# A change to a kernel

A Trainium2 kernel in raw Bass. Each change is traced through the code before it is run; then its result is given, and at the end why.

## The inputs

From the reference program:

~~~python
kernel_name = 'mk_conv_preact_d1_conv_nhwc128_6d1b78'
_drawn_inputs = setup_inputs
def setup_inputs(seed: int = 0):
    np.random.seed(seed)
    _w = jnp.asarray
    def _rec_inputs():
        import jax
        import jax.numpy as jnp
        _gk = jax.random.key(seed)
        x = -0.000125 + 0.9999 * jax.random.normal(jax.random.fold_in(_gk, 1), (16, 64, 256, 128), jnp.float32)
        return x
    x = _rec_inputs()
    def _L0_conv_setup():
        import jax, jax.numpy as jnp
        import numpy as np
        NUM_HEAD = 2
        key = jax.random.key(seed)
        k1, k2, k3 = jax.random.split(key, 3)
        B, G, L, C = (16, 64, 256, 128)
        x = jax.random.normal(k1, (B, G, L, C), dtype=jnp.float32)
        W_qkv = jax.random.normal(k2, (3 * C, C), dtype=jnp.float32) * C ** (-0.5)
        b_qkv = jax.random.normal(k3, (3 * C,), dtype=jnp.float32) * 0.02
        return {'x': x, 'W_qkv': W_qkv, 'b_qkv': b_qkv}
    _L0_conv_all = _L0_conv_setup()
    _L0_conv_in = {k: v for k, v in _L0_conv_all.items() if k in ('W_qkv', 'b_qkv', )}
    del _L0_conv_all
    return {
        "x": x,
        "L0_conv_W_qkv": _L0_conv_in["W_qkv"],
        "L0_conv_b_qkv": _L0_conv_in["b_qkv"],
    }
def setup_inputs(seed=0):
    import zlib
    import numpy as np
    out = dict(_drawn_inputs(seed))
    spreads = {}
    factors = {}
    for name, (base, spread) in spreads.items():
        noise = np.random.default_rng([zlib.crc32(name.encode()), seed]).standard_normal(out[name].shape)
        drawn = base * np.exp(spread * noise) if base else spread * noise
        out[name] = jnp.asarray(drawn.astype(out[name].dtype))
    for name, factor in factors.items():
        out[name] = (out[name] * factor).astype(out[name].dtype)
    return out
~~~

## The kernel

This version passes the check below. Lines that stand in the diff are not repeated here, as marked.

~~~python
import math
from contextlib import ExitStack
import concourse.bass as bass
from concourse import mybir
F32 = mybir.dt.float32
F32R = mybir.dt.float32r
F16 = mybir.dt.float16
I32 = mybir.dt.int32
ALU = mybir.AluOpType
ACT = mybir.ActivationFunctionType
AX = mybir.AxisListType
P = 128
UNROLL = 4
P_SCALE = 2.0 ** 15
V_TOP = 2.0 ** 14
EPS = 1e-5
def groupnorm_attention(nc: bass.Bass, x: bass.AP, w: bass.AP, b: bass.AP, out: bass.AP):
    IMAGES, ROWS, TOK, C = x.shape
    HEADS, GROUPS = 2, 32
    HC = C // HEADS
    GC = C // GROUPS
    J = TOK // P
    BLOCKS = IMAGES * ROWS
    LAST = BLOCKS - 1
    SCALE = 1.0 / math.sqrt(C)
    NORM_COUNT = ROWS * TOK * GC
    HALF_COUNT = ROWS * J * GC // 2
    assert C == P and J == 2 and ROWS * J * GC == 512 and BLOCKS % UNROLL == 0
    PAIRS = ROWS // 2
    STATS_FROM = ROWS - UNROLL - GROUPS
    assert STATS_FROM % UNROLL == 0
    LOADS = 8
    LB = ROWS // LOADS
    x_img = x.rearrange("n r (p j) c -> n p r (j c)", j=J)
    out_pairs = out.rearrange("n (k r) (p j) c -> (n k) p r (j c)", r=2, j=J)
    with ExitStack() as ctx:
        def sb(name, shape, dt=F32):
            return ctx.enter_context(nc.sbuf_tensor(name, shape, dt))
        def bank(name):
            return ctx.enter_context(nc.psum_tensor(name, [P, 512], F32))
        def sem(name):
            return ctx.enter_context(nc.semaphore(name))
        image = sb("image", [P, 2, ROWS, J * C])
# ... lines 44 to 70 stand in the diff
        dev = sb("dev", [P, GROUPS, 2])
        wide = sb("wide", [P, 2, GROUPS, GC])
        norm = sb("norm", [P, 2, 2])
        mean_of = sb("mean_of", [P, P])
        var_of = sb("var_of", [P, P])
        xt_bank = bank("xt_bank")
        qk_bank = bank("qk_bank")
        v_bank = bank("v_bank")
        s_bank = [bank(f"s_bank{h}") for h in range(HEADS)]
        t_bank = [bank(f"t_bank{h}") for h in range(HEADS)]
        o_bank = bank("o_bank")
        o_view = o_bank[:, 0:J * HEADS * (HC + 1)].rearrange("p (a c) -> p a c", c=HC + 1)
        loaded = [sem(f"loaded{i}") for i in range(2)]
# ... lines 84 to 90 stand in the diff
        qk_done = sem("qk_done")
        qkhi_done = sem("qkhi_done")
        qklo_done = sem("qklo_done")
        v_done = sem("v_done")
        vhi_done = sem("vhi_done")
        vlo_done = sem("vlo_done")
        s_done = sem("s_done")
        max_done = [sem(f"max_done{h}") for h in range(HEADS)]
        exp_done = [sem(f"exp_done{h}") for h in range(HEADS)]
        t_done = [sem(f"t_done{h}") for h in range(HEADS)]
        phi_done = [sem(f"phi_done{h}") for h in range(HEADS)]
        plo_done = [sem(f"plo_done{h}") for h in range(HEADS)]
# ... lines 103 to 108 stand in the diff
        stat_mm = sem("stat_mm")
        w_loaded = sem("w_loaded")
# ... lines 111 to 117 stand in the diff
        @block.sync
        def _(sp):
            def load_image(img, part, parity):
                rows = slice(part * LB, (part + 1) * LB)
                sp.dma_start(image[:, parity, rows, :], x_img[img, :, rows, :]).then_inc(loaded[parity], 16)
            def refill(g0, row0, parity, k):
                if not known_below(g0, UNROLL):
                    sp.wait_ge(xt_done, g0 + (2 * k + 2 - 4))
                    sp.wait_ge(xb_done, g0 + (2 * k + 2 - 4))
                sp.dma_start(x_ring[:, 2 * k:2 * k + 2, :],
                             image[:, parity, bass.ds(row0 + 2 * k, 2), :]).then_inc(ring_in[k], 16)
            def store(g0, pair0, k):
                sp.wait_ge(y_done, g0 + (2 * k + 2))
                sp.dma_start(out_pairs[bass.ds(pair0 + k, 1)].rearrange("a p r c -> (a p) r c"),
                             y_ring[:, 2 * k:2 * k + 2, :]).then_inc(stored[k], 16)
            sp.dma_start(w_in[:, :, :], w.rearrange("(t d) c -> d t c", d=P)).then_inc(w_loaded, 16)
            for t in range(3):
                sp.dma_start(b_in[:, t:t + 1], b[t * P:(t + 1) * P].rearrange("(d a) -> d a", a=1)).then_inc(w_loaded, 16)
            for part in range(LOADS):
                load_image(0, part, 0)
            def run_image(img, par, is_first, is_last):
                g = img * ROWS
                if is_first:
                    sp.wait_ge(loaded[par], 16 * LOADS)
                    refill(0, 0, par, 0)
                    refill(0, 0, par, 1)
                if not is_last:
                    if not is_first:
                        for k in range(2):
                            sp.wait_ge(ring_in[k], 4 * g)
                    for part in range(LOADS):
                        load_image(img + 1, part, 1 - par)
                with sp.Fori(0, ROWS // UNROLL - 1) as t:
                    for k in range(2):
                        refill(t * UNROLL + g + UNROLL, t * UNROLL + UNROLL, par, k)
                    for k in range(2):
                        store(t * UNROLL + g, t * 2 + img * PAIRS, k)
                if not is_last:
                    for k in range(2):
                        refill(g + ROWS, 0, 1 - par, k)
                for k in range(2):
                    store(g + (ROWS - UNROLL), img * PAIRS + (PAIRS - 2), k)
            run_image(0, 0, True, False)
            with sp.Fori(0, IMAGES // 2 - 1) as q:
                for s in range(2):
                    run_image(q * 2 + (1 + s), 1 - s, False, False)
            run_image(IMAGES - 1, (IMAGES - 1) % 2, False, True)
            for k in range(2):
                sp.wait_ge(stored[k], 16 * BLOCKS // 4)
        def schedule(eng, step):
            def run_image(img, par, first, last):
                g = img * ROWS
                start = 0
                if first:
                    for u in range(UNROLL):
                        step(g, u, par, u, None)
                    start = UNROLL
                with eng.Fori(0, (STATS_FROM - start) // UNROLL) as t:
                    for u in range(UNROLL):
                        step(t * UNROLL + g + start, u, par, None, None)
                with eng.Fori(0, GROUPS // UNROLL) as t:
                    for u in range(UNROLL):
                        step(t * UNROLL + g + STATS_FROM, u, par, None,
                             None if last else ("measure", g, t * UNROLL + u))
                for u in range(UNROLL):
                    step(g + (ROWS - UNROLL), u, par, ROWS - UNROLL + u, None if last else ("finish", img + 1))
            run_image(0, 0, True, False)
            with eng.Fori(0, IMAGES // 2 - 1) as q:
                for s in range(2):
                    run_image(q * 2 + (1 + s), 1 - s, False, False)
            run_image(IMAGES - 1, (IMAGES - 1) % 2, False, True)
        def ahead(base, u, row, par, n):
            if isinstance(base, int) and base + u + n > LAST:
                return None
            return 1 - par if row is not None and row + n >= ROWS else par
        def split(base, v):
            return base + v // UNROLL * UNROLL, v % UNROLL
        @block.tensor
        def _(pe):
            def x_transpose(base, v):
# ... lines 198 to 228 stand in the diff
                if not known_below(base, 1 - v):
                    for h in range(HEADS):
                        pe.wait_ge(exp_done[h], base + v)
                m = v % 2
                for a in range(J):
                    for n, (q, k) in enumerate(((qk_lo, qk_hi), (qk_hi, qk_lo), (qk_hi, qk_hi))):
                        for h in range(HEADS):
                            c = slice(h * HC, (h + 1) * HC)
                            mm = pe.matmul(s_bank[h][:, a * TOK:(a + 1) * TOK], q[c, m, 0, a * P:(a + 1) * P],
                                           k[c, m, 1, :], start=(n == 0), stop=(n == 2))
                mm.then_inc(s_done, 1)
            def p_transpose(base, v, h):
                pe.wait_ge(exp_done[h], base + (v + 1))
                if not known_below(base, 1 - v):
                    pe.wait_ge(plo_done[h], base + v)
                for j in range(J):
                    for a in range(J):
                        mm = pe.transpose(t_bank[h][:, j * TOK + a * P:j * TOK + (a + 1) * P],
                                          prob[:, v % 2, h, a, j * P:(j + 1) * P], ident[:, :])
                mm.then_inc(t_done[h], 1)
            def values(base, v):
                pe.wait_ge(vlo_done, base + (v + 1))
                if not known_below(base, 1 - v):
                    pe.wait_ge(o_done, base + v)
                m = v % 2
                for h in range(HEADS):
                    pe.wait_ge(plo_done[h], base + (v + 1))
                    for a in range(J):
                        for j in range(J):
                            c = slice(j * TOK + a * P, j * TOK + (a + 1) * P)
                            for n, (pp, vv) in enumerate(((p_lo, v_hi), (p_hi, v_lo), (p_hi, v_hi))):
                                mm = pe.matmul(o_view[:, a * HEADS + h, :], pp[:, m, h, c], vv[:, m, j, h, :],
                                               start=(j == 0 and n == 0), stop=(j == J - 1 and n == 2))
                mm.then_inc(pv_done, 1)
            def statistics(n, part):
                if part == 0:
                    pe.wait_ge(stat_step, n + 1)
                    pe.matmul(xt_bank[:, 256:256 + GROUPS], mean_of[:, :], st[:, 0, :],
                              start=True, stop=True).then_inc(stat_mm, 1)
                elif part == 1:
                    pe.wait_ge(stat_step, n + 6)
                    pe.matmul(xt_bank[:, 256:256 + GROUPS], var_of[:, :], st[:, 3, :],
                              start=True, stop=True).then_inc(stat_mm, 1)
                else:
                    pe.wait_ge(stat_step, n + 20)
                    for i in range(2):
                        mm = pe.transpose(xt_bank[:, 256 + i * P:256 + (i + 1) * P],
                                          wide[:, i, :, :].rearrange("p g c -> p (g c)"), ident[:, :])
                    mm.then_inc(stat_mm, 1)
            pe.wait_ge(const_done, 8)
            pe.wait_ge(setup_dve, 9)
            for t in range(3):
                pe.transpose(s_bank[0][:, t * P:(t + 1) * P], w_in[:, t, :], ident[:, :])
            for i in range(2):
                mm = pe.transpose(s_bank[1][:, i * P:(i + 1) * P], spread[:, i, :], ident[:, :])
            mm.then_inc(setup_pe, 1)
# ... lines 285 to 321 stand in the diff
                if not known_below(base, 2 - v):
                    act.wait_ge(s_done, base + (v - 1))
                for t in range(2):
                    ins = act.activation(qk_hi[:, m, t, :], qk_bank[:, t * TOK:(t + 1) * TOK], ACT.Identity,
                                         bias=b_in[:, t:t + 1])
                ins.then_inc(qkhi_done, 1)
            def v_high(base, v):
# ... lines 329 to 337 stand in the diff
                if not known_below(base, 2 - v):
                    act.wait_ge(t_done[h], base + (v - 1))
                for a in range(J):
                    ins = act.activation(prob[:, m, h, a, :], s_bank[h][:, a * TOK:(a + 1) * TOK], ACT.Exp,
                                         bias=neg_max[:, m, h, a:a + 1])
                ins.then_inc(exp_done[h], 1)
            def p_high(base, v, h):
                act.wait_ge(t_done[h], base + (v + 1))
                if not known_below(base, 2 - v):
                    act.wait_ge(pv_done, base + (v - 1))
# ... lines 348 to 355 stand in the diff
                exponent(base, u, 0)
# ... lines 357 to 378 stand in the diff
                for t in range(2):
                    ins = dve.scalar_tensor_tensor(out=qk_lo[:, m, t, :], in0=qk_bank[:, t * TOK:(t + 1) * TOK],
# ... lines 381 to 392 stand in the diff
                    dve.wait_ge(s_done, base + (v + 1))
                dve.tensor_reduce(neg_max[:, m, h, :], s_bank[h][:, :].rearrange("p (a k) -> p a k", a=J),
                                  AX.X, ALU.max, negate=True).then_inc(max_done[h], 1)
            def p_low(base, v, h):
                dve.wait_ge(phi_done[h], base + (v + 1))
                dve.scalar_tensor_tensor(out=p_lo[:, v % 2, h, :], in0=t_bank[h][:, :], scalar=P_SCALE,
                                         in1=p_hi[:, v % 2, h, :], op0=ALU.mult,
                                         op1=ALU.subtract).then_inc(plo_done[h], 1)
            def sums(base, v):
                dve.wait_ge(pv_done, base + (v + 1))
                dve.reciprocal(rsum[:, v % 2, :], o_view[:, :, HC]).then_inc(rsum_done, 1)
            def divide(base, v):
# ... lines 405 to 424 stand in the diff
                    dve.wait_ge(stat_step, at[0])
                if part == 0:
                    dve.wait_ge(bn_done, (images + 1) * GROUPS)
                    chain(dve.tensor_tensor(st[:, 0, :], bn[:, :, 0, 1], bn[:, :, 1, 1], ALU.add))
                    dve.wait_ge(stat_mm, images * 3 + 1)
                    chain(dve.tensor_copy(st[:, 1, :], xt_bank[:, 256:256 + GROUPS]))
                elif part == 1:
                    chain(dve.tensor_tensor(dev[:, :, :], bn[:, :, :, 1],
                                            st[:, 1, :].unsqueeze(2).broadcast_to([P, GROUPS, 2]), ALU.subtract))
                    chain(dve.tensor_tensor(dev[:, :, :], dev[:, :, :], dev[:, :, :], ALU.mult))
# ... lines 435 to 445 stand in the diff
                                            float(0x5F3759DF), ALU.mult, ALU.add))
                    for _ in range(3):
                        chain(dve.tensor_tensor(st[:, 2, :], st[:, 5, :], st[:, 5, :], ALU.mult))
                        chain(dve.scalar_tensor_tensor(out=st[:, 2, :], in0=st[:, 2, :], scalar=-0.5,
                                                       in1=st[:, 4, :], op0=ALU.mult, op1=ALU.mult))
                        chain(dve.scalar_tensor_tensor(out=st[:, 5, :], in0=st[:, 2, :], scalar=1.5,
                                                       in1=st[:, 5, :], op0=ALU.add, op1=ALU.mult))
                    chain(dve.tensor_copy(wide[:, 1, :, :],
                                          st[:, 5, :].unsqueeze(2).broadcast_to([P, GROUPS, GC])))
# ... lines 455 to 460 stand in the diff
                ins.then_inc(setup_dve, 1)
                dve.wait_ge(setup_dve, n[0])
            dve.wait_ge(w_loaded, 64)
            dve.tensor_reduce(v_bound[:, 0:1], w_in[:, 2, :], AX.X, ALU.add, apply_absolute_value=True)\
                .then_inc(setup_dve, 1)
            n[0] += 1
            chain(dve.tensor_scalar(w_in[:, 0, :], w_in[:, 0, :], SCALE, None, ALU.mult))
            chain(dve.tensor_scalar(v_bound[:, 1:2], v_bound[:, 0:1], math.sqrt(NORM_COUNT), 2.0 ** -60,
                                    ALU.mult, ALU.max))
            chain(dve.tensor_scalar(v_bound[:, 2:3].bitcast(I32), v_bound[:, 1:2].bitcast(I32), 0x7F800000, None,
                                    ALU.bitwise_and))
            chain(dve.tensor_scalar(v_bound[:, 2:3], v_bound[:, 2:3], 1.0 / V_TOP, None, ALU.mult))
            chain(dve.reciprocal(v_bound[:, 3:4], v_bound[:, 2:3]))
            chain(dve.tensor_scalar(w_in[:, 2, :], w_in[:, 2, :], v_bound[:, 3:4], None, ALU.mult))
            dve.wait_ge(const_done, 4)
# ... lines 476 to 485 stand in the diff
                chain(dve.tensor_copy(v_bias[:, j, :], s_bank[1][:, P:2 * P]))
            assert n[0] == 15
# ... lines 488 to 502 stand in the diff
                    g = stats[1]
                    if u == 0:
                        dve.wait_ge(loaded[1 - par], (g + ROWS * par) * (16 * LOADS // (2 * ROWS)) + 16 * LOADS)
                    measure(stats[2], 1 - par)
                if not known_below(base, 1 - u):
# ... lines 508 to 531 stand in the diff
                if not known_below(base, 4 - v):
                    pool.wait_ge(y_done, base + (v - 3))
                pool.tensor_tensor(xb_ring[:, m, :], x_ring[:, m, :],
                                   v_bias[:, :, :].rearrange("p j c -> p (j c)"), ALU.add).then_inc(xb_done, 1)
# ... lines 536 to 546 stand in the diff
            pool.memset(var_of[:, :], 1.0 / NORM_COUNT).then_inc(const_done, 1)
            pool.wait_ge(const_done, 3)
            pool.affine_select(out=ident[:, :], in_=ident[:, :], compare_op=ALU.not_equal, fill=1.0, base=0,
                               pattern=[[-1, P]], channel_multiplier=1).then_inc(const_done, 1)
            for m in range(2):
                pool.memset(v_hi[:, m, :, :, HC:HC + 1], 1.0).then_inc(const_done, 1)
                pool.memset(v_lo[:, m, :, :, HC:HC + 1], 0.0).then_inc(const_done, 1)
# ... lines 554 to 567 stand in the diff
def kernel(**inputs):
    import numpy as _np
    import concourse.bacc as _bacc
    from concourse import mybir as _mybir
    from concourse.bass_utils import run_bass_kernel_spmd as _run
    nc = _bacc.Bacc("TRN2", target_bir_lowering=False, num_devices=1)
    arrays, args = {}, []
    for name in _INS:
        a = _np.ascontiguousarray(inputs[name])
        arrays[f"in_{name}_dram"] = a
        args.append(nc.dram_tensor(f"in_{name}_dram", a.shape, _mybir.dt.from_np(a.dtype), kind="ExternalInput").ap())
    shape = inputs["x"].shape
    args.append(nc.dram_tensor("out_0_dram", shape, _mybir.dt.float32, kind="ExternalOutput").ap())
    groupnorm_attention(nc, *args)
    r = _run(nc, [arrays], core_ids=[0])
    return r.results[0]["out_0_dram"]
~~~

## The check

Each version is built for the chip and then run in the instruction-level simulator with its race detector on. The run must end, and the outputs must be finite and agree with the reference within bounds. A version can fail by a data race, a semaphore race, a deadlock, NaN or inf, wrong values, a read of memory that it has not written, or a refusal by the build. The simulator fills memory that was never written with NaN and refuses most reads of bytes that still belong to an earlier tile.

## Change 1, to the kernel above

~~~diff
--- before.py
+++ after.py
@@ -44,27 +44,30 @@
         x_ring = sb("x_ring", [P, 4, J * C])
         xb_ring = sb("xb_ring", [P, 4, J * C])
         y_ring = sb("y_ring", [P, 4, J * C])
-        xn = sb("xn", [P, 2, TOK])
-        xn_hi = sb("xn_hi", [P, 2, TOK], F32R)
-        xn_lo = sb("xn_lo", [P, 2, TOK], F32R)
+        xc_hi = sb("xc_hi", [P, 2, TOK], F32R)
+        xc_lo = sb("xc_lo", [P, 2, TOK], F32R)
         qk_hi = sb("qk_hi", [P, 2, 2, TOK], F32R)
         qk_lo = sb("qk_lo", [P, 2, 2, TOK], F32R)
         prob = sb("prob", [P, 2, HEADS, J, TOK])
         p_hi = sb("p_hi", [P, 2, HEADS, J * TOK], F16)
         p_lo = sb("p_lo", [P, 2, HEADS, J * TOK], F16)
+        v_full = sb("v_full", [P, 2, J, HEADS, HC])
         v_hi = sb("v_hi", [P, 2, J, HEADS, HC + 1], F16)
         v_lo = sb("v_lo", [P, 2, J, HEADS, HC + 1], F16)
         neg_max = sb("neg_max", [P, 2, HEADS, J])
         rsum = sb("rsum", [P, 2, J * HEADS])
-        o_norm = sb("o_norm", [P, 2, J, HEADS, HC])
+        o_norm = sb("o_norm", [P, 2, J * HEADS, HC])
+        o_back = sb("o_back", [P, 2, J * HEADS * HC])
         ident = sb("ident", [P, P])
         w_in = sb("w_in", [P, 3, C])
         b_in = sb("b_in", [P, 3])
-        w_hi = sb("w_hi", [P, 3, C], F32R)
-        w_lo = sb("w_lo", [P, 3, C], F32R)
+        w_t = sb("w_t", [P, 3, C])
+        w_norm = sb("w_norm", [P, 3, C])
+        w_hi = sb("w_hi", [P, 2, 3, C], F32R)
+        w_lo = sb("w_lo", [P, 2, 3, C], F32R)
         v_bound = sb("v_bound", [P, 4])
         spread = sb("spread", [P, 2, P])
-        v_back = sb("v_back", [P, C])
+        v_back = sb("v_back", [P, J, C])
         v_bias = sb("v_bias", [P, J, C])
         bn = sb("bn", [P, GROUPS, 2, 3])
         st = sb("st", [P, 6, GROUPS])
@@ -84,7 +87,6 @@
         ring_in = [sem(f"ring_in{i}") for i in range(2)]
         stored = [sem(f"stored{i}") for i in range(2)]
         xt_done = sem("xt_done")
-        xn_done = sem("xn_done")
         xhi_done = sem("xhi_done")
         xlo_done = sem("xlo_done")
         xb_done = sem("xb_done")
@@ -103,6 +105,7 @@
         pv_done = sem("pv_done")
         rsum_done = sem("rsum_done")
         o_done = sem("o_done")
+        back_done = sem("back_done")
         y_done = sem("y_done")
         bn_done = sem("bn_done")
         stat_step = sem("stat_step")
@@ -111,7 +114,7 @@
         const_done = sem("const_done")
         setup_dve = sem("setup_dve")
         setup_pe = sem("setup_pe")
-        STAT_STEPS = 21
+        STAT_STEPS = 24
         block = ctx.enter_context(nc.Block())
         def known_below(base, n):
             return isinstance(base, int) and base < n
@@ -198,31 +201,31 @@
                 g, m = split(base, v)
                 pe.wait_ge(ring_in[m // 2], 4 * g + 16)
                 if not known_below(base, 1 - v):
-                    pe.wait_ge(xn_done, base + v)
+                    pe.wait_ge(xlo_done, base + v)
                 for j in range(J):
                     mm = pe.transpose(xt_bank[:, j * P:(j + 1) * P], x_ring[:, m, j * C:(j + 1) * C], ident[:, :])
                 mm.then_inc(xt_done, 1)
-            def project_qk(base, v):
+            def project_qk(base, v, par):
                 pe.wait_ge(xlo_done, base + (v + 1))
                 if not known_below(base, 1 - v):
                     pe.wait_ge(qklo_done, base + v)
                 m = v % 2
                 for t in range(2):
                     o = qk_bank[:, t * TOK:(t + 1) * TOK]
-                    pe.matmul(o, w_lo[:, t, :], xn_hi[:, m, :], start=True, stop=False)
-                    pe.matmul(o, w_hi[:, t, :], xn_lo[:, m, :], start=False, stop=False)
-                    mm = pe.matmul(o, w_hi[:, t, :], xn_hi[:, m, :], start=False, stop=True)
+                    pe.matmul(o, w_lo[:, par, t, :], xc_hi[:, m, :], start=True, stop=False)
+                    pe.matmul(o, w_hi[:, par, t, :], xc_lo[:, m, :], start=False, stop=False)
+                    mm = pe.matmul(o, w_hi[:, par, t, :], xc_hi[:, m, :], start=False, stop=True)
                 mm.then_inc(qk_done, 1)
-            def project_v(base, v):
+            def project_v(base, v, par):
                 if not known_below(base, 1 - v):
-                    pe.wait_ge(vlo_done, base + v)
+                    pe.wait_ge(vhi_done, base + v)
                 m = v % 2
                 for j in range(J):
                     o = v_bank[:, j * C:(j + 1) * C]
                     c = slice(j * P, (j + 1) * P)
-                    pe.matmul(o, xn_lo[:, m, c], w_hi[:, 2, :], start=True, stop=False)
-                    pe.matmul(o, xn_hi[:, m, c], w_lo[:, 2, :], start=False, stop=False)
-                    mm = pe.matmul(o, xn_hi[:, m, c], w_hi[:, 2, :], start=False, stop=True)
+                    pe.matmul(o, xc_lo[:, m, c], w_hi[:, par, 2, :], start=True, stop=False)
+                    pe.matmul(o, xc_hi[:, m, c], w_lo[:, par, 2, :], start=False, stop=False)
+                    mm = pe.matmul(o, xc_hi[:, m, c], w_hi[:, par, 2, :], start=False, stop=True)
                 mm.then_inc(v_done, 1)
             def scores(base, v):
                 pe.wait_ge(qklo_done, base + (v + 1))
@@ -285,37 +288,40 @@
             for part in range(3):
                 statistics(0, part)
             pe.wait_ge(stat_step, STAT_STEPS)
-            pe.wait_ge(setup_dve, 13)
             x_transpose(0, 0)
             x_transpose(0, 1)
-            project_qk(0, 0)
-            project_v(0, 0)
+            project_qk(0, 0, 0)
+            project_v(0, 0, 0)
             def step(base, u, par, row, stats):
                 scores(base, u)
-                if ahead(base, u, row, par, 1) is not None:
-                    project_qk(base, u + 1)
+                if stats is not None and stats[0] == "finish" and u < 3:
+                    pe.wait_ge(xlo_done, base + (u + 2))
+                    statistics(stats[1] * STAT_STEPS, u)
+                    pe.wait_ge(stat_step, stats[1] * STAT_STEPS + (2, 8, 21)[u])
+                if ahead(base, u, row, par, 2) is not None:
+                    x_transpose(base, u + 2)
+                nxt = ahead(base, u, row, par, 1)
+                if nxt is not None:
+                    if stats is not None and stats[0] == "finish" and u == 3:
+                        pe.wait_ge(stat_step, (stats[1] + 1) * STAT_STEPS)
+                    project_qk(base, u + 1, nxt)
                 if not known_below(base, 1 - u):
                     values(base, u - 1)
-                if ahead(base, u, row, par, 1) is not None:
-                    project_v(base, u + 1)
+                if nxt is not None:
+                    project_v(base, u + 1, nxt)
                 p_transpose(base, u, 0)
-                if stats is not None and stats[0] == "finish" and u < 3:
-                    pe.wait_ge(xn_done, base + (u + 2))
-                    statistics(stats[1] * STAT_STEPS, u)
-                    pe.wait_ge(stat_step, stats[1] * STAT_STEPS + (2, 8, STAT_STEPS)[u])
-                if ahead(base, u, row, par, 2) is not None:
-                    x_transpose(base, u + 2)
                 p_transpose(base, u, 1)
             schedule(pe, step)
             values(LAST - UNROLL + 1, UNROLL - 1)
         @block.scalar
         def _(act):
-            def x_high(base, v):
-                m = v % 2
-                act.wait_ge(xn_done, base + (v + 1))
+            def x_high(base, v, par):
+                m = v % 2
+                act.wait_ge(xt_done, base + (v + 1))
                 if not known_below(base, 2 - v):
                     act.wait_ge(v_done, base + (v - 1))
-                act.activation(xn_hi[:, m, :], xn[:, m, :], ACT.Copy).then_inc(xhi_done, 1)
+                act.activation(xc_hi[:, m, :], xt_bank[:, 0:TOK], ACT.Identity,
+                               bias=norm[:, par, 0:1]).then_inc(xhi_done, 1)
             def qk_high(base, v):
                 m = v % 2
                 act.wait_ge(qk_done, base + (v + 1))
@@ -329,9 +335,11 @@
                 act.wait_ge(v_done, base + (v + 1))
                 if not known_below(base, 2 - v):
                     act.wait_ge(pv_done, base + (v - 1))
-                act.activation(v_hi[:, v % 2, :, :, 0:HC],
-                               v_bank[:, 0:J * C].rearrange("p (j h c) -> p j h c", j=J, h=HEADS),
-                               ACT.Copy).then_inc(vhi_done, 1)
+                bank_view = v_bank[:, 0:J * C].rearrange("p (j h c) -> p j h c", j=J, h=HEADS)
+                if not known_below(base, 2 - v):
+                    act.wait_ge(vlo_done, base + (v - 1))
+                act.activation(v_full[:, v % 2, :, :, :], bank_view, ACT.Copy)
+                act.activation(v_hi[:, v % 2, :, :, 0:HC], bank_view, ACT.Copy).then_inc(vhi_done, 1)
             def exponent(base, v, h):
                 m = v % 2
                 act.wait_ge(max_done[h], base + (v + 1))
@@ -348,8 +356,8 @@
                 act.activation(p_hi[:, v % 2, h, :], t_bank[h][:, :], ACT.Copy,
                                scale=P_SCALE).then_inc(phi_done[h], 1)
             act.wait_ge(setup_dve, 13)
-            x_high(0, 0)
-            x_high(0, 1)
+            x_high(0, 0, 0)
+            x_high(0, 1, 0)
             qk_high(0, 0)
             v_high(0, 0)
             def step(base, u, par, row, stats):
@@ -357,22 +365,22 @@
                 if ahead(base, u, row, par, 1) is not None:
                     qk_high(base, u + 1)
                 exponent(base, u, 1)
+                nxt = ahead(base, u, row, par, 2)
+                if nxt is not None:
+                    x_high(base, u + 2, nxt)
                 if ahead(base, u, row, par, 1) is not None:
                     v_high(base, u + 1)
                 p_high(base, u, 0)
-                if ahead(base, u, row, par, 2) is not None:
-                    x_high(base, u + 2)
                 p_high(base, u, 1)
             schedule(act, step)
         @block.vector
         def _(dve):
-            def normalise(base, v, par):
-                m = v % 2
-                dve.wait_ge(xt_done, base + (v + 1))
-                if not known_below(base, 2 - v):
-                    dve.wait_ge(xlo_done, base + (v - 1))
-                dve.tensor_scalar(xn[:, m, :], xt_bank[:, 0:TOK], norm[:, par, 0:1], norm[:, par, 1:2],
-                                  ALU.subtract, ALU.mult).then_inc(xn_done, 1)
+            def x_low(base, v, par):
+                m = v % 2
+                dve.wait_ge(xhi_done, base + (v + 1))
+                dve.scalar_tensor_tensor(out=xc_lo[:, m, :], in0=xt_bank[:, 0:TOK], scalar=norm[:, par, 0:1],
+                                         in1=xc_hi[:, m, :].bitcast(F32), op0=ALU.add,
+                                         op1=ALU.subtract).then_inc(xlo_done, 1)
             def qk_low(base, v):
                 m = v % 2
                 dve.wait_ge(qkhi_done, base + (v + 1))
@@ -381,12 +389,6 @@
                                                    scalar=b_in[:, t:t + 1], in1=qk_hi[:, m, t, :].bitcast(F32),
                                                    op0=ALU.add, op1=ALU.subtract)
                 ins.then_inc(qklo_done, 1)
-            def v_low(base, v):
-                m = v % 2
-                dve.wait_ge(vhi_done, base + (v + 1))
-                dve.tensor_tensor(v_lo[:, m, :, :, 0:HC],
-                                  v_bank[:, 0:J * C].rearrange("p (j h c) -> p j h c", j=J, h=HEADS),
-                                  v_hi[:, m, :, :, 0:HC], ALU.subtract).then_inc(vlo_done, 1)
             def row_max(base, v, h):
                 m = v % 2
                 if h == 0:
@@ -405,20 +407,16 @@
                 m = v % 2
                 dve.wait_ge(rsum_done, base + (v + 1))
                 if not known_below(base, 2 - v):
-                    dve.wait_ge(y_done, base + (v - 1))
-                for a in range(J):
-                    for h in range(HEADS):
-                        n = a * HEADS + h
-                        ins = dve.scalar_tensor_tensor(out=o_norm[:, m, a, h, :], in0=o_view[:, n, 0:HC],
-                                                       scalar=rsum[:, m, n:n + 1], in1=v_back[:, h * HC:(h + 1) * HC],
-                                                       op0=ALU.mult, op1=ALU.mult)
-                ins.then_inc(o_done, 1)
+                    dve.wait_ge(back_done, base + (v - 1))
+                dve.tensor_tensor(o_norm[:, m, :, :], o_view[:, :, 0:HC],
+                                  rsum[:, m, :].unsqueeze(2).broadcast_to([P, J * HEADS, HC]),
+                                  ALU.mult).then_inc(o_done, 1)
             def measure(group, par):
                 dve.bn_stats(bn[:, bass.ds(group, 1), :, :].rearrange("p g a b -> p (g a b)"),
                              image[:, par, :, :].rearrange("p r (j c) -> p (r j) c", j=J)[:, :, bass.ds(group * GC, GC)]
                              ).then_inc(bn_done, 1)
             def statistics(n, images, par, part):
-                at = [n + (0, 2, 8)[part]]
+                at = [n + (0, 2, 8, 21)[part]]
                 def chain(ins):
                     at[0] = at[0] + 1
                     ins.then_inc(stat_step, 1)
@@ -435,11 +433,11 @@
                     chain(dve.scalar_tensor_tensor(out=dev[:, :, :], in0=dev[:, :, :], scalar=float(HALF_COUNT),
                                                    in1=bn[:, :, :, 2], op0=ALU.mult, op1=ALU.add))
                     chain(dve.tensor_tensor(st[:, 3, :], dev[:, :, 0], dev[:, :, 1], ALU.add))
-                    chain(dve.tensor_copy(wide[:, 0, :, :],
-                                          st[:, 1, :].unsqueeze(2).broadcast_to([P, GROUPS, GC])))
+                    chain(dve.tensor_scalar(wide[:, 0, :, :], st[:, 1, :].unsqueeze(2).broadcast_to([P, GROUPS, GC]),
+                                            -1.0, None, ALU.mult))
                     dve.wait_ge(stat_mm, images * 3 + 2)
                     chain(dve.tensor_scalar(st[:, 4, :], xt_bank[:, 256:256 + GROUPS], EPS, None, ALU.add))
-                else:
+                elif part == 2:
                     chain(dve.tensor_scalar(st[:, 2, :].bitcast(I32), st[:, 4, :].bitcast(I32), 1, None,
                                             ALU.logical_shift_right))
                     chain(dve.tensor_scalar(st[:, 5, :].bitcast(I32), st[:, 2, :].bitcast(I32), -1.0,
@@ -455,6 +453,11 @@
                     dve.wait_ge(stat_mm, images * 3 + 3)
                     chain(dve.tensor_copy(norm[:, par, :],
                                           xt_bank[:, 256:512].rearrange("p (i q) -> p i q", i=2)[:, :, 0]))
+                else:
+                    chain(dve.tensor_scalar(w_norm[:, :, :], w_t[:, :, :], norm[:, par, 1:2], None, ALU.mult))
+                    chain(dve.tensor_copy(w_hi[:, par, :, :], w_norm[:, :, :]))
+                    chain(dve.tensor_tensor(w_lo[:, par, :, :], w_norm[:, :, :], w_hi[:, par, :, :].bitcast(F32),
+                                            ALU.subtract))
             n = [0]
             def chain(ins):
                 n[0] += 1
@@ -476,10 +479,9 @@
             chain(dve.tensor_scalar(spread[:, 0, :], mean_of[:, :], 0.0, v_bound[:, 2:3], ALU.mult, ALU.add))
             chain(dve.tensor_scalar(spread[:, 1, :], mean_of[:, :], 0.0, b_in[:, 2:3], ALU.mult, ALU.add))
             dve.wait_ge(setup_pe, 1)
-            chain(dve.tensor_copy(w_hi[:, :, :], s_bank[0][:, 0:3 * P].rearrange("p (t c) -> p t c", t=3)))
-            chain(dve.tensor_tensor(w_lo[:, :, :], s_bank[0][:, 0:3 * P].rearrange("p (t c) -> p t c", t=3),
-                                    w_hi[:, :, :].bitcast(F32), ALU.subtract))
-            chain(dve.tensor_copy(v_back[:, :], s_bank[1][:, 0:P]))
+            chain(dve.tensor_copy(w_t[:, :, :], s_bank[0][:, 0:3 * P].rearrange("p (t c) -> p t c", t=3)))
+            for j in range(J):
+                chain(dve.tensor_copy(v_back[:, j, :], s_bank[1][:, 0:P]))
             dve.tensor_scalar(b_in[:, 0:1], b_in[:, 0:1], SCALE, None, ALU.mult).then_inc(setup_dve, 1)
             n[0] += 1
             for j in range(J):
@@ -488,15 +490,16 @@
             dve.wait_ge(loaded[0], 16 * LOADS)
             for group in range(GROUPS):
                 measure(group, 0)
-            for part in range(3):
+            for part in range(4):
                 statistics(0, 0, 0, part)
-            normalise(0, 0, 0)
-            normalise(0, 1, 0)
+            x_low(0, 0, 0)
+            x_low(0, 1, 0)
             qk_low(0, 0)
-            v_low(0, 0)
             def step(base, u, par, row, stats):
                 row_max(base, u, 0)
                 row_max(base, u, 1)
+                if stats is not None and stats[0] == "finish":
+                    statistics(stats[1] * STAT_STEPS, stats[1], 1 - par, u)
                 if not known_below(base, 1 - u):
                     sums(base, u - 1)
                 if stats is not None and stats[0] == "measure":
@@ -508,24 +511,21 @@
                     divide(base, u - 1)
                 if ahead(base, u, row, par, 1) is not None:
                     qk_low(base, u + 1)
-                    v_low(base, u + 1)
-                p_low(base, u, 0)
-                if stats is not None and stats[0] == "finish" and u < 3:
-                    statistics(stats[1] * STAT_STEPS, stats[1], 1 - par, u)
                 nxt = ahead(base, u, row, par, 2)
                 if nxt is not None:
-                    normalise(base, u + 2, nxt)
+                    x_low(base, u + 2, nxt)
+                p_low(base, u, 0)
                 p_low(base, u, 1)
             schedule(dve, step)
             sums(LAST - UNROLL + 1, UNROLL - 1)
             divide(LAST - UNROLL + 1, UNROLL - 1)
         @block.gpsimd
         def _(pool):
-            def x_low(base, v):
-                m = v % 2
-                pool.wait_ge(xhi_done, base + (v + 1))
-                pool.tensor_tensor(xn_lo[:, m, :], xn[:, m, :], xn_hi[:, m, :].bitcast(F32),
-                                   ALU.subtract).then_inc(xlo_done, 1)
+            def v_low(base, v):
+                m = v % 2
+                pool.wait_ge(vhi_done, base + (v + 1))
+                pool.tensor_tensor(v_lo[:, m, :, :, 0:HC], v_full[:, m, :, :, :], v_hi[:, m, :, :, 0:HC],
+                                   ALU.subtract).then_inc(vlo_done, 1)
             def add_bias(base, v):
                 g, m = split(base, v)
                 pool.wait_ge(ring_in[m // 2], 4 * g + 16)
@@ -536,11 +536,13 @@
             def finish(base, v):
                 g, m = split(base, v)
                 pool.wait_ge(o_done, base + (v + 1))
+                pool.tensor_tensor(o_back[:, v % 2, :], o_norm[:, v % 2, :, :].rearrange("p a c -> p (a c)"),
+                                   v_back[:, :, :].rearrange("p j c -> p (j c)"), ALU.mult).then_inc(back_done, 1)
+                pool.wait_ge(back_done, base + (v + 1))
                 pool.wait_ge(xb_done, base + (v + 1))
                 if not known_below(base, 4 - v):
                     pool.wait_ge(stored[m // 2], 4 * g)
-                pool.tensor_tensor(y_ring[:, m, :], xb_ring[:, m, :],
-                                   o_norm[:, v % 2, :, :, :].rearrange("p j h c -> p (j h c)"),
+                pool.tensor_tensor(y_ring[:, m, :], xb_ring[:, m, :], o_back[:, v % 2, :],
                                    ALU.add).then_inc(y_done, 1)
             pool.memset(ident[:, :], 0.0).then_inc(const_done, 1)
             pool.memset(mean_of[:, :], 1.0 / (2 * P)).then_inc(const_done, 1)
@@ -554,14 +556,14 @@
             pool.wait_ge(setup_dve, 15)
             add_bias(0, 0)
             add_bias(0, 1)
-            x_low(0, 0)
-            x_low(0, 1)
+            v_low(0, 0)
             def step(base, u, par, row, stats):
                 if not known_below(base, 1 - u):
                     finish(base, u - 1)
                 if ahead(base, u, row, par, 2) is not None:
                     add_bias(base, u + 2)
-                    x_low(base, u + 2)
+                if ahead(base, u, row, par, 1) is not None:
+                    v_low(base, u + 1)
             schedule(pool, step)
             finish(LAST - UNROLL + 1, UNROLL - 1)
 _INS = ["x", "L0_conv_W_qkv", "L0_conv_b_qkv"]
~~~

### Trace

1. Hunks in order.
 - Buffers: `xn*` become `xc_hi/xc_lo`; `v_full`, `o_back`, `w_t`, `w_norm` are new; `w_hi/w_lo` gain a parity; `v_back` gains J; `o_norm` is reshaped.
 - Semaphores: `xn_done` goes, `back_done` comes; `STAT_STEPS` is 24.
 - PE: `x_transpose` waits `xlo_done`; the projections take a parity; `project_v` waits `vhi_done`; the startup `setup_dve` wait goes; the step is reordered.
 - ACT: `x_high` reads `xt_bank` with bias `norm`; `v_high` also writes `v_full`; the step is reordered.
 - DVE: `x_low` replaces `normalise`; `v_low` leaves; `divide` is one instruction; statistics gain part 3 and a negated mean; setup and step change.
 - Pool: `v_low` replaces `x_low`; `finish` has two instructions.

2. Space, per partition. `image` is 131072 bytes, rings 12288, xc pair 4096, qk pair 8192, `prob` 8192, p pair 8192, `v_full` 2048, v pair 2080, `o_norm` plus `o_back` 4096, `w_in`, `w_t`, `w_norm` 4608, `w_hi` plus `w_lo` 6144. Everything else is about 7.5 KB. The sum is near 198500 against about 212992. It fits. No bank is added.

3. Setup counts. `setup_dve`: reduce 1, chains to 7, spread 8 and 9, `w_t` 10, `v_back` 11 and 12, `b_in` 13, `v_bias` 14 and 15. `assert n[0] == 15` holds and ACT's wait for 13 still covers `b_in`. PE lost `pe.wait_ge(setup_dve, 13)`. Could PE overwrite `s_bank` before DVE has read it? `scores(0,0)` waits `qklo_done`, and PE waited `stat_step` 24; both follow setup chains that each wait. Closed. Pool waits 15 before reading `v_back`.

4. Statistics counts. Part 0 ends at n+2. Part 1: dev 3, 4, 5, then `st[:,3]` 6, wide 7, `st[:,4]` 8. PE part 1 waits n+6, correct. Part 2: 9 and 10, nine in the loop to 19, wide 20, `norm` 21; PE part 2 waits n+20. Part 3 starts from `(0, 2, 8, 21)[part]` and ends at 24. Every chain waits for its own count, so `norm`, `w_norm` and `w_hi` are complete before the next instruction reads them.

5. Arithmetic. `wide[:,0]` is -mean, so `norm[:,par,0]` is -mean; Identity with that bias gives x-mean, and `x_low` forms (x + -mean) - hi. `w_t` has the input channel on partitions, and `norm[:, par, 1:2]` is per channel, so scaling the rows of `w_t` equals scaling x. The v column scale sits on the other axis and commutes. `dev` still subtracts `st[:,1]`, the positive mean. Values match.

6. `xt_bank` sharing. ACT reads after `xt_done` v+1, DVE after `xhi_done` v+1, PE rewrites after `xlo_done >= base + v`. For v=1, base 0: `known_below(0, 0)` is false, so it waits for 1. For v=6 it waits for 6, so items 0 to 5 have been read. The two readers never overlap, which matters because the Trainium skill's page on PSUM counts read against read in one bank and quadrant as a collision. In finish steps PE waits `xlo_done, base + (u + 2)`, so `x_low(u+1)` has finished; then it waits n+(2,8,21)[u] before `x_transpose(u+2)`, so DVE's reads of columns 256 and up are over. At start the wait for 24 does this. Closed.

7. `norm` visibility to ACT. Row 64 is first centred at u=2: `ahead` with row 62, n=2 gives 1-par. ACT waits for `xt_done` of that transpose, which PE issued after `stat_step` n+21. So `norm[:,1-par]` is written first. At startup `xt_done` 1 follows stat 24. At u=0 and u=1 rows 62 and 63 keep par. The old readers of that parity finished an image earlier, seen by DVE through `xhi_done`.

8. Weights by parity. Part 3 runs on DVE at u=3; PE waits `(stats[1] + 1) * STAT_STEPS` before `project_qk(base, 4, nxt)`. `stats[1]` is img+1, so the base is 24(img+1), which continues image 0's 0 to 24. For the last transition, img 14: base 360, end 384. Could the overwritten half still be read by PE? Its last read was the previous image's row 63; DVE has since waited on many `pv_done` values later in PE order. Closed.

9. xc slots. `x_high(v)` waits `v_done >= v-1`, so `project_v(v-2)` has finished, and `project_qk(v-2)` before it: the TensorE page states matmuls complete in program order. `xc_lo` inherits this through `xhi_done`. `x_low(v-2)` is covered because the projection waited for `xlo_done`.

10. v path. `v_high` writes `v_full` without an increment, then `v_hi` with one. Is the first write covered by `vhi_done`? The Trainium skill calls the ScalarE queue strict FIFO, and the second write streams after the first on that engine; its page gives no separate fence figure for write followed by increment. The pair in `qk_high` has the same form, with `qk_hi` t=0 depending on t=1's increment, and nothing in the instruction reads `v_full`. The first has at least a whole instruction behind it. Accepted as a small remaining doubt. Slot reuse: `vlo_done >= v-1` means `v_low(v-2)` is done; `pv_done >= v-1` frees `v_hi` and, through `vhi_done`, `v_lo`. `v_bank` now has one reader, ACT, and `project_v` waits for it. Pool's operands are all SBUF; columns 0:HC miss the memset column.

11. Output. `divide` reads one PSUM operand and broadcast `rsum`, after `rsum_done`. Order a*HEADS+h with c matches `(j c)` of `v_back`. `o_norm` reuse waits `back_done >= v-1`: `finish(v-2)`'s multiply is done. `o_back` is written and read by Pool on the same partitions with `pool.wait_ge(back_done, base + (v + 1))` between. Reuse two steps later is after the `back_done` wait of the step between, whose multiply Pool issued after the add, so that wait covers the add; and PE or DVE never touches it.

12. Deadlock, middle step u. PE: scores(u) needs `qk_low(u)` and exp(u-1), both step u-1. `x_transpose(u+2)` needs `x_low(u+1)`, DVE step u-1. `project_qk(u+1)` needs the same. `values(u-1)` needs p_low(u-1), Pool `v_low(u-1)` from Pool step u-2, and divide(u-2) from DVE step u-1. `project_v(u+1)` needs `v_high(u)` from ACT step u-1. ACT: `x_high(u+2)` needs the transpose already ahead of values, and `v_done` u+1; `v_high(u+1)` needs values(u-1), `v_low(u-1)` and project_v(u+1), none of which needs ACT's later work. DVE: sums(u-1) needs values(u-1); qk_low(u+1), x_low(u+2), p_low(u) follow ACT's order. Pool: finish(u-1) needs divide(u-1), then `v_low(u+1)`. No cycle.

13. Finish steps for deadlock. DVE does row_max(u) twice, then statistics; PE does scores(u), then its statistics, needing only `x_low(u+1)`. At u=3 DVE part 3 needs no PE matmul, and PE waits for it after scores(3) and the transpose of row 65, whose `xlo_done` wait is met in DVE step 2. First trip: ACT runs x_high 0 and 1 before qk_high(0); PE issues transpose 1 after `xlo_done` 1. DVE x_low(0) is available then. Last trip: `ahead` is None for u=3 and n=1, and for u=2 and 3 with n=2, alike on all engines.

14. Weighing. No fault was found in counts, space, values or order. The riskiest new access is ACT's read of `norm` for the next image's row 0, closed by PE's `pe.wait_ge(stat_step, stats[1] * STAT_STEPS + (2, 8, 21)[u])` ahead of `x_transpose`. The forecast is a pass, with slight doubt over the uncounted `v_full` write.

Verdict before the run: it passes the check (chance of passing: 87 in 100).

### Result

The version passed the check.

## Why change 1 passed

A near version deadlocked:

~~~text
DeadlockException: Deadlock detected!
simulate(): machine quiescent with 11 timeline(s) still parked — deadlock:
  Core 0: PE waits for DVE, DVE waits for PE.
  The program has branches, so an instruction said to be still to come may never run.
  Core 0: PE is stuck at I-1449 (Matmult, kernel.py:269): stat_step (Sem133) is 24 and must be >= 25. DVE I-6804 (TensorTensor, kernel.py:426) would add 1, but comes 3 instructions after I-6799, where DVE is stuck; 71 more instructions would add to it.
[cut]
~~~

From that version to this one:

~~~diff
--- before.py
+++ after.py
@@ -499,4 +499,6 @@
                 row_max(base, u, 0)
                 row_max(base, u, 1)
+                if stats is not None and stats[0] == "finish":
+                    statistics(stats[1] * STAT_STEPS, stats[1], 1 - par, u)
                 if not known_below(base, 1 - u):
                     sums(base, u - 1)
@@ -508,6 +510,4 @@
                 if not known_below(base, 1 - u):
                     divide(base, u - 1)
-                if stats is not None and stats[0] == "finish":
-                    statistics(stats[1] * STAT_STEPS, stats[1], 1 - par, u)
                 if ahead(base, u, row, par, 1) is not None:
                     qk_low(base, u + 1)
~~~

The fragile place is the first finish step. There PE runs `scores(base, u)`, then `statistics(stats[1] * STAT_STEPS, u)`, and only later `values(base, u - 1)`. Part 0 of those statistics starts with `pe.wait_ge(stat_step, n + 1)`, which for image 1 means 24 + 1 = 25. DVE raises the count to 25 with its first `chain` in part 0.

On DVE, `sums(base, u - 1)` starts with `dve.wait_ge(pv_done, base + (v + 1))`, and only `values(u-1)` on PE supplies that increment. In this version DVE calls `statistics(stats[1] * STAT_STEPS, stats[1], 1 - par, u)` right after the two `row_max` calls, ahead of `sums`. PE therefore gets 25 before DVE waits for `pv_done` in `sums`.

The near version put the call after `divide`. Its message shows PE at I-1449 with `stat_step` 24, needing 25, and DVE I-6804 (the add of part 0) still to come behind I-6799. I-6799 is likely the `pv_done` wait in `sums`; the message does not name its semaphore.

The rule comes from the code: each engine runs its own stream in order, so two waits that each need an increment behind the other never end. The passing order also serves u of 1 and 2, where PE again waits on `stat_step` before `values`.

The trace in hindsight. The forecast was right. Step 13 decided it: it put DVE's statistics straight after `row_max`, but never named `sums` or its `pv_done` wait, which is the cycle the near version ran into.

False in step 13: "needing only `x_low(u+1)`". PE's block also waits on `stat_step`: n + 1, n + 6 and n + 20 inside the parts, then n + 2, n + 8 and n + 21 before the transpose. Those waits depend on DVE's place in its step.

The result settles, for the simulator only, step 10's open doubt about the uncounted `v_full` write, which rested on the strict FIFO queue and on the like form of `qk_high`. On the chip that doubt stays open (not run).

To carry over. When a change moves one engine's block of waits ahead of work that another engine awaits, as here with PE's `statistics` ahead of `values`, check that the other engine issues the matching increments before its own wait on that work, here `sums`.
